# A change to a kernel

A Trainium2 kernel in raw Bass. Each change is traced through the code before it is run; then its result is given, and at the end why.

## The inputs

The reference program's inputs, by name, type and shape:

~~~text
L0_attn_a_hidden_states: float32 [2, 1024, 256]
L0_attn_a_Wq: float32 [256, 256]
L0_attn_a_bq: float32 [256]
L0_attn_a_Wk: float32 [256, 256]
L0_attn_a_bk: float32 [256]
L0_attn_a_Wv: float32 [256, 256]
L0_attn_a_bv: float32 [256]
L0_attn_a_Wo: float32 [256, 256]
L0_attn_a_bo: float32 [256]
L0_attn_b_wq: float32 [256, 256]
L0_attn_b_wk: float32 [256, 64]
L0_attn_b_wv: float32 [256, 64]
L0_attn_b_wo: float32 [256, 256]
L0_ffn_w_gate: float32 [256, 1024]
L0_ffn_w_up: float32 [256, 1024]
L0_ffn_w_down: float32 [1024, 256]
~~~

## The kernel

This version passes the check below. Parts that the changes do not touch are left out, as marked.

~~~python
from contextlib import ExitStack
import concourse.bass as bass
from concourse import mybir
F32 = mybir.dt.float32
BF16 = mybir.dt.bfloat16
ALU = mybir.AluOpType
ACT = mybir.ActivationFunctionType
AX = mybir.AxisListType
P = 128
BATCH, SEQ, D = 2, 1024, 256
TOKENS = BATCH * SEQ
TILES = TOKENS // P
BT = SEQ // P
DK = D // P
HEADS, HD = 32, 8
KV_HEADS = 8
WINDOW = 128
MASK = -10000000000.0
SCALE = 1.0 / float(HD) ** 0.5
EPS = 1e-5
INNER = 1024
BANK = 512
HALF = SEQ // BANK
GH = 4
GPB = HEADS // GH
GROUPS = BATCH * GPB
PARTS = 3
BLOCKS = 6
RUNS = ((0, 3), (3, 2), (5, 1))
ROWS = HD * BLOCKS
PAR = 64
UNITS = HALF * BT
CHUNKS = GH * BT
CPH = CHUNKS // HALF
LAG = 2
SHIFT = 2
TURN = 4
LEAD = CHUNKS - 2 * SHIFT
PRING = 4
CH = TOKENS // BANK
CT = BANK // P
BAND_AT = 7 * P
AREA = 23552
TWO_ONES = (1.0019378662109375, -1.0058441162109375)
VW = 32
def masked_blocks(unit):
    qh, kt = divmod(unit, BT)
    return [(kind, kt + kind - qh * (BANK // P)) for kind in (0, 1)
            if kt + kind < BT and (kt + kind) // (BANK // P) == qh]
def chunk_of(c):
    qh, r = divmod(c, CPH)
    head, qt = divmod(r, BT // HALF)
    return qh, head, qt
SLOTS = GH * UNITS + HALF
S_BANKS = (0, 1, 7)
def slot_of(u, head, ahead=True):
    return 1 + GH * u + head + (u >= TURN) + (u >= BT + TURN and ahead)
def turn_slot(g, qh):
    if qh:
        return GH * TURN + 1
    return 0 if isinstance(g, int) and g == 0 else GH * (BT + TURN) + 2 - SLOTS
MASKED_UNITS = [u for u in range(UNITS) if masked_blocks(u)]
MPG = len(MASKED_UNITS)
def hybrid_kernel(nc, x_in, wq_a, bq_a, wk_a, bk_a, wv_a, bv_a, wo_a, bo_a,
                  wq_b, wk_b, wv_b, wo_b, w_gate, w_up, w_down, out):
    ctx = ExitStack()
    with ctx:
        def sb(name, shape, dt=F32):
            return ctx.enter_context(nc.sbuf_tensor(name, shape, dt))
        def sem(name):
            return ctx.enter_context(nc.semaphore(name))
        def dram(name, shape, dt):
            return nc.dram_tensor(name, shape, dt, kind="Internal").ap()
# ... lines 74 to 112 left out
        def carve(at, shape, dt):
            n = 1
            for size in shape:
                n *= size
            end = at + n * (4 if dt == F32 else 2) // 4
            assert end <= AREA, end
            v = area[:, at:end]
            if dt != F32:
                v = v.bitcast(dt)
            names = "abcd"[:len(shape)]
            return v.rearrange("p (" + " ".join(names) + ") -> p " + " ".join(names),
                               **dict(zip(names, shape))), end
# ... lines 125 to 162 left out
        def xn_of(k, c):
            return xn_b if k == 2 and c >= 2 else xn
        psum = ctx.enter_context(nc.psum_tensor("psum", [P, 8, BANK], F32))
        PV_BANK = 6
# ... lines 167 to 188 left out
        v_ready, v_done = sem("v_ready"), sem("v_done")
# ... lines 190 to 192 left out
        mT_ready, slot_used = sem("mT_ready"), sem("slot_used")
# ... lines 194 to 197 left out
        x_biased, x_attended, x_fed = sem("x_biased"), sem("x_attended"), sem("x_fed")
# ... lines 199 to 201 left out
        QUARTERS = [
            [(0, 0, P), (1, 0, P), (0, 1, P), (1, 1, P)],
            [(0, 0, P), (1, 0, KV_HEADS * HD), (0, 1, P)],
        ]
        PCH = [2 * len(q) for q in QUARTERS]
        PBASE = [0, BATCH * PCH[0]]
        VCH = [BT // 2, 1]
        VBASE = [0, BATCH * VCH[0]]
        V_BANKS = [[(6, 7), (6, 7)], [(4, 4), (7, 7)]]
        ORDER = [[(0, 0), (1, 0), (0, 1), (1, 1), (2, 0), (3, 0), (2, 1), (3, 1)],
                 [(0, 0), (1, 0), (2, 0), (0, 1), (1, 1), (2, 1)]]
        def proj_bank(a, b, i):
            if a == 1 and b == 0:
                return 6 + i % 2
            if a == 1:
                return (0, 1, 2, 0, 1, 0)[i]
            return i % 2 if b else i % 4
        def turned_banks(k, c):
            if k == 2 and c == 3:
                return (0, 1)
            return (2, 3) if (k == 2 and c == 2) or (k % 2 and c == 0) else (6, 7)
        O_BANKS = [(2, 3), (4, 5), (6, 7), (6, 7)]
        SD = 16 * len(RUNS)
        NQ = [len(q) for q in QUARTERS]
        QBASE = [0, BATCH * NQ[0]]
        w_a = [[wqkvo[0], wqkvo[1], wqkvo[2], wqkvo[3]], [wqo_b[0], wkv_b[0], wkv_b[1], wqo_b[1]]]
        STACK_DMAS = 64
        V_EARLY = 2
        V_CHUNKS = [(1, 3, 9, 11, 13, 15), (CPH + 9,)]
        P_CHUNKS = [range(0, CPH, 2), range(CPH + 2, CPH + 8, 2)]
        P_FIRST = [0, HALF + 1]
        def in_feed(a, g, c):
            return a == 1 and isinstance(g, int) and g == 0 and c < CPH
        def max_bank(a, g, c):
            return 6 if in_feed(a, g, c) else 2 + 2 * (c % 2)
        def turn_bank(a, g, qh):
            return 6 if in_feed(a, g, CPH * qh) else S_BANKS[turn_slot(g, qh) % len(S_BANKS)]
        SLOT = [0, 1, 2, 3, 0, 1, 2, 3] + [4, 5, 9, 6, 7, 8]
        def stored(slot, pairs):
            return SD * SLOT[:pairs].count(slot)
        def loads(G, buf):
            return STACK_DMAS // 2 * (G - buf) + STACK_DMAS
        block = ctx.enter_context(nc.Block())
        @block.sync
        def _(sp):
            def load_x(c):
                b, half = divmod(c, HALF)
                sp.dma_start(x[:, c * CT:(c + 1) * CT, :],
                             x_in[b, half * BANK:(half + 1) * BANK].rearrange("(t p) d -> p t d", p=P)
                             ).then_inc(x_loaded[c], 16)
# ... lines 252 to 264 left out
            def load_late_weights():
                for w, src in zip((*wqo_b, *wkv_b), (wq_b, wo_b, wk_b, wv_b)):
                    sp.dma_start(w[:], src.rearrange("(k p) n -> p k n", p=P)).then_inc(w_loaded[1], 16)
                for w, src in ((wg, w_gate), (wu, w_up)):
                    sp.dma_start(w[:], src.rearrange("(k p) n -> p k n", p=P)).then_inc(wf_loaded, 16)
                sp.dma_start(wd[:].rearrange("p (h r) n -> p h r n", h=2),
                             w_down.rearrange("(h p r) n -> p h r n", h=2, r=4)).then_inc(wf_loaded, 16)
# ... lines 272 to 288 left out
            def split_whole(a, b, j):
                sp.wait_ge(lo_done, PBASE[a] + b * PCH[a] + ORDER[a].index((j, 1)) + 1)
# ... lines 291 to 309 left out
            def store_first_stacks():
                for j in range(2):
                    split_whole(0, 0, j)
                    store_rows(0, 0, j, 0, GH * HD, lead_stored)
                sp.wait_ge(lead_stored, 2 * SD)
                load_max_stack(0, 0, 0)
                for j in range(2):
                    store_rows(0, 0, j, GH * HD, P, stacks_stored[SLOT[j]])
# ... lines 318 to 332 left out
            def load_st_rows(a, g, buf):
                for par in range(2):
                    lo = PAR * par
                    qs = (q_stacks, q_stacks_b)[a]
                    sp.dma_start(q_st[lo:lo + ROWS, buf, :, :],
                                 qs[g, par::2].rearrange("a d k t -> (d k) a t")).then_inc(st_loaded[buf], 16)
                    if a == 0:
                        sp.dma_start(k_st[lo:lo + ROWS, buf, :, :],
                                     k_stacks[g, par::2].rearrange("a d k t -> (d k) a t")).then_inc(st_loaded[buf], 16)
                    else:
                        sp.dma_start(k_st[lo:lo + ROWS, buf, 0, :],
                                     k_stacks_b[g].rearrange("d k t -> (d k) t")).then_inc(st_loaded[buf], 16)
            def load_max_stack(a, g, buf):
                if not isinstance(g, int) or g >= 2 or a:
                    sp.wait_ge(max_ready, CHUNKS * (GROUPS * a + g - 1))
                load_max_rows(a, g, buf)
            def load_st_stack(a, g, buf):
                if not isinstance(g, int) or g >= 2 or a:
                    sp.wait_ge(st_ready, GH * UNITS * (GROUPS * a + g - 1))
                load_st_rows(a, g, buf)
# ... lines 353 to 365 left out
            def store_ctx(a, g, qh):
                sp.wait_ge(ctx_copied, HALF * (GROUPS * a + g) + qh + 1)
                sp.dma_start(ctx_rows[a][g, :, :, qh * BANK:(qh + 1) * BANK], ctx_sb[:, qh, :]).then_inc(ctx_stored, 16)
            def group(a, g, buf, first=False, ahead=2):
                if ahead >= 1:
                    load_st_stack(a, g + 1, 1 - buf)
                if ahead >= 2:
                    load_max_stack(a, g + 2, buf)
                if not first:
                    store_ctx(a, g - 1, 1)
                move_max(a, g, buf, 1)
                store_ctx(a, g, 0)
                if ahead >= 1:
                    move_max(a, g + 1, 1 - buf, 0)
            def stored_all(a, batches):
                n = QBASE[a] + batches * NQ[a]
                for i in sorted(set(SLOT[QBASE[a]:n])):
                    sp.wait_ge(stacks_stored[i], stored(i, n))
            def store_inverses(a, b):
                sp.dma_start(sums[:, b, :],
                             ctx_rows[a][b * GPB:(b + 1) * GPB, :, HD, :].rearrange(
                                 "g i (s c) -> g i s c", c=2 * P)).then_inc(sums_loaded, 16)
                sp.wait_ge(isums_ready, BATCH * a + b + 1)
                sp.dma_start(inv_rows[a][b].rearrange("h (s c) -> h s c", c=2 * P),
                             isums[:, b, :]).then_inc(inv_stored, 16)
                sp.wait_ge(inv_stored, 16 * (BATCH * a + b + 1))
            def load_ctx(a, b):
                for c in (HALF * b, HALF * b + 1):
# ... lines 394 to 406 left out
            for a in range(2):
# ... lines 408 to 432 left out
                group(a, GROUPS - 2, 0, ahead=1)
                sp.wait_ge(max_ready, CHUNKS * GROUPS * (a + 1))
                load_ctx(a, 0)
                group(a, GROUPS - 1, 1, ahead=0)
# ... lines 437 to 440 left out
            for c in range(TILES // 2):
                sp.wait_ge(x_fed, 8 + c + 1)
                b, t = divmod(2 * c, BT)
                sp.dma_start(out[b, t * P:(t + 2) * P, :].rearrange("(t p) d -> p t d", p=P),
# ... lines 445 to 447 left out
        def _(pe):
            def norm_transpose(k, c):
                n = 4 * k + c
                if k == 2 and c == 1:
                    pe.wait_ge(rest_done, PBASE[1] + 3)
                if k == 2 and c == 2:
                    pe.wait_ge(hid_done, 32)
                if k == 2 and c == 3:
                    pe.wait_ge(rest_done, PBASE[1] + PCH[1] + 3)
                for tp in range(2):
                    pe.wait_ge(ln_xn, CT * n + 2 * tp + 2)
                    if 2 * n + tp >= 2:
                        pe.wait_ge(ln_evac, 2 * n + tp - 1)
                    for t in range(2):
                        for d in range(DK):
                            mm = pe.transpose(psum[:, turned_banks(k, c)[tp], (t * DK + d) * P:(t * DK + d + 1) * P],
                                              xn_of(k, c)[:, c % 2 * CT + 2 * tp + t, d * P:(d + 1) * P], ident[:])
                    mm.then_inc(ln_tr, 1)
            def project_half(a, b, i):
                j, half = ORDER[a][i]
                w, m, rows = QUARTERS[a][j]
                n = PBASE[a] + b * PCH[a] + i
                if i == 0:
                    pe.wait_ge(w_loaded[1] if a else wqk_loaded, 64 if a else 32)
                pe.wait_ge(ln_evac, 2 * (4 * 2 * a + HALF * b + half) + 2)
                if a == 1 and b == 1 and i < 3:
                    pe.wait_ge(hid_done, 32)
                else:
                    behind = 4 if a == 0 and b == 0 else 2
                    if n >= behind:
                        pe.wait_ge(rest_done, n - behind + 1)
                for k in range(DK):
                    mm = pe.matmul(psum[0:rows, proj_bank(a, b, i), :], w_a[a][w][:, k, m * P:m * P + rows],
                                   xnT[:, k, b * SEQ + half * BANK:b * SEQ + (half + 1) * BANK],
                                   start=(k == 0), stop=(k == DK - 1))
                mm.then_inc(proj_ready, 1)
            def project_v(a, b, v):
                if a == 1:
                    pe.wait_ge(x_fed, 4 + 4 * b)
                elif b == 0 and v == 0:
                    pe.wait_ge(w_loaded[0], 32)
                    pe.wait_ge(ln_evac, 8)
                width = (D, KV_HEADS * HD)[a]
                per = BANK // width
                n = VBASE[a] + b * VCH[a] + v
                if n >= 2:
                    pe.wait_ge(v_done, n - 1)
                for t in range(per):
                    tok = b * SEQ + (v * per + t) * P
                    for k in range(DK):
                        mm = pe.matmul(psum[:, V_BANKS[a][b][v % 2], t * width:(t + 1) * width], xnT[:, k, tok:tok + P],
                                       w_a[a][2][:, k, :], start=(k == 0), stop=(k == DK - 1))
                mm.then_inc(v_ready, 1)
            def max_scores(a, g, buf, c):
                qh, head, qt = chunk_of(c)
                tile, n = qh * (BT // HALF) + qt, CHUNKS * (GROUPS * a + g) + c
                if c == 0:
                    pe.wait_ge(max_loaded[buf], loads(GROUPS * a + g, buf))
                    if in_feed(a, g, c):
                        pe.wait_ge(rest_done, PBASE[1] + PCH[1])
                if not isinstance(g, int) or n >= 2:
                    pe.wait_ge(max_used, n if in_feed(a, g, c) else n - 1)
                for half in (1, 0):
                    lo = PAR * half
                    mm = pe.matmul(psum[:, max_bank(a, g, c) + half, :],
                                   q_max[lo:lo + ROWS, buf, head, tile * P:(tile + 1) * P],
                                   k_max_b[lo:lo + ROWS, buf, :] if a else k_max[lo:lo + ROWS, buf, head, :],
                                   start=True, stop=True)
                mm.then_inc(max_ready, 1)
            def turn_max(a, g, qh):
                n = HALF * (GROUPS * a + g) + qh
                pe.wait_ge(mparts_ready, n + 1)
                slot = SLOTS * (GROUPS * a + g) + turn_slot(g, qh)
                if slot >= len(S_BANKS):
                    pe.wait_ge(slot_used, slot - len(S_BANKS) + 1)
                bank = psum[:, turn_bank(a, g, qh), :].bitcast(BF16)
                pe.transpose(bank[0:CPH * PARTS, 0:P], mparts[:, qh].rearrange("p a c i -> p (a c i)"),
                             ident_bf[:]).then_inc(mT_ready, 1)
            def scores(a, g, buf, u, head, ahead):
# ... lines 527 to 532 left out
                if slot >= len(S_BANKS):
                    pe.wait_ge(slot_used, slot - len(S_BANKS) + 1)
                lo = PAR * (head % 2)
                pe.matmul(psum[:, S_BANKS[slot % len(S_BANKS)], :],
# ... lines 537 to 539 left out
            def times_v(a, g, buf, u, part, ahead):
                qh, kt = divmod(u, BT)
                if part == 0:
                    if a == 1 and u in MASKED_UNITS:
                        pe.wait_ge(masked, MPG * g + MASKED_UNITS.index(u) + 1)
                    else:
                        pe.wait_ge(slot_used, SLOTS * (GROUPS * a + g) + slot_of(u, GH - 1, ahead) + 1)
                    if u == 0:
                        pe.wait_ge(vaug_ready, GROUPS * a + g + 1)
# ... lines 549 to 555 left out
                if part == 1:
                    mm.then_inc(pv_done, 1)
            def group(a, g, buf, first=False, ahead=True):
                for u in range(UNITS):
                    if u == TURN:
                        turn_max(a, g, 1)
                    if u == BT + TURN and ahead:
                        turn_max(a, g + 1, 0)
                    if not ahead and BT <= u < BT + CT:
                        project_tile(a, u - BT)
                    v = (u - LAG) % UNITS
                    of = (a, g, buf, v) if u >= LAG else (a, g - 1, 1 - buf, v)
                    for step in range(2):
                        scores(a, g, buf, u, 2 * step, ahead)
                        c = LEAD + 2 * u + step
                        if c < CHUNKS:
                            max_scores(a, g, buf, c)
                        elif ahead:
                            max_scores(a, g + 1, 1 - buf, c - CHUNKS)
                        if u < LAG and first:
                            scores(a, g, buf, u, 2 * step + 1, ahead)
                        elif v % BT:
                            scores(a, g, buf, u, 2 * step + 1, ahead)
                            times_v(*of, step, ahead or u < LAG)
                        else:
                            if step:
                                times_v(*of, 0, ahead or u < LAG)
                                times_v(*of, 1, ahead or u < LAG)
                            scores(a, g, buf, u, 2 * step + 1, ahead)
            def project_tile(a, tile):
                c, t = divmod(tile, 4)
                pair = t // 2
                if t == 0:
                    pe.wait_ge(ctxn_ready, 4 * a + c + 1)
                if c == 3 and t % 2 == 0:
                    pe.wait_ge(x_attended, 8 * a + 4 + pair + 1)
                for m in range(DK):
                    mm = pe.matmul(psum[:, O_BANKS[c][pair], t % 2 * D:(t % 2 + 1) * D],
                                   ctxn[:, c % 2, m, t * P:(t + 1) * P], w_a[a][3][:, m, :],
                                   start=(m == 0), stop=(m == DK - 1))
                if t % 2:
                    mm.then_inc(o_ready, 1)
            def project_out(a, c):
                for t in range(4):
                    project_tile(a, 4 * c + t)
            def gate_up(f, c, h, leading=()):
                pe.wait_ge(ln_evac, 2 * (4 * (2 * f + 1) + c) + 2)
                for r in range(4):
                    n = 32 * f + 8 * c + 4 * h + r
                    cols = slice(h * 4 * P + r, (h + 1) * 4 * P, 4)
                    for w, base, done in ((wg, 0, gate_ready), (wu, 2, up_ready)):
                        if n >= 2:
                            pe.wait_ge(hid_done, n - 1)
                        for k in range(DK):
                            mm = pe.matmul(psum[:, base + r % 2, :], w[:, k, cols],
                                           xnT[:, k, c * BANK:(c + 1) * BANK], start=(k == 0), stop=(k == DK - 1))
                        mm.then_inc(done, 1)
                    if leading:
                        max_scores(1, 0, 0, leading[r])
            def down(f, c, first=0, last=INNER // P - 1, leading=()):
                half = INNER // P // 2
                pe.wait_ge(sparse_done, 8 * f + 2 * c + last // half + 1)
                if f == 0 and c == 2 and first == 0:
                    pe.wait_ge(v_done, VBASE[1] + VCH[1])
                for pair in range(2):
                    if c and first == 0:
                        pe.wait_ge(x_fed, 8 * f + 2 * (c - 1) + pair + 1)
                    for t in range(2):
                        tok = (2 * pair + t) * P
                        to = psum[:, 4 + pair, t * D:(t + 1) * D]
                        for i in range(first, last + 1):
                            mm = pe.matmul(to, hid[:, c % 2, i, tok:tok + P], wd[:, i, :],
                                           start=(i == 0 and (c < 3 or t == 0)), stop=(i == INNER // P - 1),
                                           skip_group_check=(c == 3))
                        if t == 1 and last == INNER // P - 1:
                            mm.then_inc(down_ready, 1)
                        if leading:
                            max_scores(1, 0, 0, leading[2 * pair + t])
            def attend(a):
                if a == 0:
                    pe.wait_ge(rest_done, PCH[0])
                else:
                    pe.wait_ge(ln_evac, 2 * (4 * 2 + 2) + 2)
                    pe.wait_ge(rest_done, PBASE[1] + PCH[1] + 3)
                    pe.wait_ge(x_fed, 8)
                for c in range(CPH * a, LEAD):
                    if a == 1 and c == CPH + 1:
                        norm_transpose(2, 3)
                        turn_max(a, 0, 0)
                    if c in P_CHUNKS[a]:
                        project_half(a, 1, P_FIRST[a] + P_CHUNKS[a].index(c))
                    if c in V_CHUNKS[a]:
                        v = (0 if a else V_EARLY) + V_CHUNKS[a].index(c)
                        project_v(a, 1 if a else v // VCH[0], v % VCH[a])
                    if a == 0 and c == CPH + 3:
                        pe.wait_ge(rest_done, BATCH * PCH[a])
                        pe.wait_ge(v_done, BATCH * VCH[a])
                        turn_max(a, 0, 0)
                    max_scores(a, 0, 0, c)
                pe.wait_ge(rest_done, PBASE[a] + BATCH * PCH[a])
                pe.wait_ge(v_done, VBASE[a] + BATCH * VCH[a])
                group(a, 0, 0, first=True)
                for i in range(0, (GROUPS - 2) // 2):
                    group(a, 2 * i + 1, 1)
                    group(a, 2 * i + 2, 0)
                group(a, GROUPS - 1, 1, ahead=False)
                for u in range(UNITS - LAG, UNITS):
                    for part in range(2):
                        times_v(a, GROUPS - 1, 1, u, part, False)
# ... lines 665 to 675 left out
            for a in range(2):
# ... lines 677 to 694 left out
                if a == 0:
# ... lines 696 to 698 left out
                        project_half(1, 0, i)
                    gate_up(a, 2, 1)
                    norm_transpose(2, 1)
                    for i in range(3, PCH[1]):
                        project_half(1, 0, i)
                    project_v(1, 0, 0)
                    gate_up(a, 3, 0)
                    down(a, 2, leading=range(0, 4))
                    gate_up(a, 3, 1, leading=range(4, 8))
                    down(a, 3, last=INNER // P // 2 - 1, leading=range(8, 12))
                    norm_transpose(2, 2)
                    for i in range(3):
                        project_half(1, 1, i)
                    down(a, 3, first=INNER // P // 2, leading=range(12, 16))
                else:
                    down(a, 1)
                    gate_up(a, 2, 1)
                    gate_up(a, 3, 0)
                    gate_up(a, 3, 1)
                    down(a, 2)
# ... lines 719 to 721 left out
        def _(act):
            def norm(k, c):
                n, lo = 4 * k + c, c % 2 * CT
                act.wait_ge(ln_mv, n + 1)
                if n == 0:
                    act.wait_ge(const_ready, 1)
                act.activation(std[:, lo:lo + CT], mv[:, lo:lo + CT, 1], ACT.Sqrt, bias=eps[:]).then_inc(ln_sd, 1)
            def copy_transposed(k, c):
                n = 4 * k + c
                for tp in range(2):
                    act.wait_ge(ln_tr, 2 * n + tp + 1)
                    act.copy(xnT[:, :, (c * CT + 2 * tp) * P:(c * CT + 2 * tp + 2) * P].rearrange(
                        "p d (t c) -> p d t c", t=2),
                        psum[:, turned_banks(k, c)[tp], :].rearrange("p (t d c) -> p d t c", t=2, d=DK)
                    ).then_inc(ln_evac, 1)
# ... lines 737 to 757 left out
            def middle(a, b, i):
                j, half = ORDER[a][i]
                w, m, rows = QUARTERS[a][j]
                n, s = PBASE[a] + b * PCH[a] + i, QBASE[a] + b * NQ[a] + j
                act.wait_ge(rest_done, n + 1)
                act.copy(parts[SLOT[s]][0:rows, 1, half * BANK:(half + 1) * BANK],
                         resid[a][0:rows, n % 2, :]).then_inc(mid_done, 1)
            def split_step(a, b, i):
                if i < PCH[a]:
                    high(a, b, i)
                if i:
                    middle(a, b, i - 1)
            def exps(a, g, u, ahead):
                G = GROUPS * a + g
                if not isinstance(g, int) or UNITS * G + u >= PRING:
                    act.wait_ge(pv_done, UNITS * G + u - PRING + 1)
                for head in range(GH):
                    act.wait_ge(st_ready, GH * (UNITS * G + u) + head + 1)
                    act.activation(probs[:, u % PRING, head, :],
                                   psum[:, S_BANKS[slot_of(u, head, ahead) % len(S_BANKS)], :], ACT.Exp,
                                   scale=SCALE).then_inc(slot_used, 1)
            def copy_turned(a, g, qh):
                n = HALF * (GROUPS * a + g) + qh
                act.wait_ge(mT_ready, n + 1)
                if not isinstance(g, int) or n >= 2:
                    act.wait_ge(mrow_stored, 16 * (n - 1))
                bank = psum[:, turn_bank(a, g, qh), :].bitcast(BF16)
                act.copy(mT[:, qh, :], bank[0:CPH * PARTS, 0:P]).then_inc(slot_used, 1)
            def copy_ctx(a, g, qh):
                n = HALF * (GROUPS * a + g) + qh
                act.wait_ge(pv_done, UNITS * (GROUPS * a + g) + (qh + 1) * BT)
                if not isinstance(g, int) or n >= 2:
                    act.wait_ge(ctx_stored, 16 * (n - 1))
                act.copy(ctx_sb[:, qh, :], psum[:, PV_BANK, :]).then_inc(ctx_copied, 1)
            def group(a, g, first=False, ahead=True):
                for u in range(UNITS):
                    if u == LAG and not first:
                        copy_ctx(a, g - 1, 1)
                    if u == BT + LAG:
                        copy_ctx(a, g, 0)
                    if u == TURN:
                        copy_turned(a, g, 1)
                    if u == BT + TURN and ahead:
                        copy_turned(a, g + 1, 0)
                    if first and a == 1 and u == BT:
                        stacks_out(a)
                    exps(a, g, u, ahead)
# ... lines 805 to 820 left out
            def stacks_out(a):
                n = QBASE[a] + BATCH * NQ[a]
                for i in sorted(set(SLOT[n - NQ[a]:n])):
                    act.wait_ge(stacks_stored[i], stored(i, n))
            def attend(a):
                if a == 0:
                    copy_turned(a, 0, 0)
                    stacks_out(a)
                group(a, 0, first=True)
                with act.Fori(0, (GROUPS - 2) // 2) as i:
                    group(a, 2 * i + 1)
                    group(a, 2 * i + 2)
                group(a, GROUPS - 1, ahead=False)
                norm(2 * a + 1, 0)
                copy_ctx(a, GROUPS - 1, 1)
# ... lines 836 to 855 left out
            for a in range(2):
# ... lines 857 to 882 left out
                silu_and_size(a, 3, 1)
                if a == 0:
                    norm(2, 2)
                    copy_transposed(2, 2)
                    for i in range(3):
                        split_step(1, 1, i)
                    norm(2, 3)
                    copy_transposed(2, 3)
                    copy_turned(1, 0, 0)
                    for i in range(3, PCH[1] + 1):
                        split_step(1, 1, i)
        @block.vector
        def _(dve):
            def measure(k, c):
                n, lo = 4 * k + c, c % 2 * CT
                if k == 0:
                    dve.wait_ge(x_loaded[c], 16)
                elif k % 2:
                    dve.wait_ge(x_attended, 8 * (k // 2) + 2 * (c + 1))
                else:
                    dve.wait_ge(x_fed, 2 * (c + 1))
                if n >= 2:
                    dve.wait_ge(ln_xn, CT * (n - 1))
                for t in range(CT):
                    ins = dve.bn_stats(stats[:, lo + t, :], x[:, c * CT + t, :])
                ins.then_inc(ln_stats, 1)
                dve.wait_ge(ln_stats, n + 1)
                for t in range(CT):
                    ins = dve.bn_aggr(mv[:, lo + t, :], stats[:, lo + t, :])
                ins.then_inc(ln_mv, 1)
            def scale(k, c):
                n, lo = 4 * k + c, c % 2 * CT
                dve.wait_ge(ln_sd, n + 1)
                if k == 2 and c == 2:
                    dve.wait_ge(stacks_stored[9], SD)
                dve.reciprocal(rstd[:, lo:lo + CT], std[:, lo:lo + CT]).then_inc(ln_rstd, 1)
                dve.wait_ge(ln_rstd, n + 1)
                for t in range(CT):
                    if n >= 2 and t % 2 == 0:
                        dve.wait_ge(ln_tr, 2 * (n - 2) + t // 2 + 1)
                    dve.tensor_scalar(xn_of(k, c)[:, lo + t, :], x[:, c * CT + t, :], mv[:, lo + t, 0:1],
                                      rstd[:, lo + t:lo + t + 1], ALU.subtract, ALU.mult).then_inc(ln_xn, 1)
            def norm(k, c):
                measure(k, c)
                scale(k, c)
            def copy_v(a, b, v):
                dve.wait_ge(v_ready, VBASE[a] + b * VCH[a] + v + 1)
                bank = psum[:, V_BANKS[a][b][v % 2], :]
                if a == 0:
                    dve.tensor_tensor(
                        vsb[:, b * GPB:(b + 1) * GPB, 2 * v:2 * v + 2, :].rearrange("p g k c -> p k g c"),
                        bank.rearrange("p (k g c) -> p k g c", k=2, g=GPB),
                        bv_rows[:].rearrange("p (o g c) -> p o g c", o=1, g=GPB).to_broadcast((P, 2, GPB, GH * HD)),
                        ALU.add).then_inc(v_done, 1)
                else:
                    dve.tensor_copy(
                        vsb[:, b * GPB:(b + 1) * GPB, :, 0:HD].rearrange("p g k c -> p k g c"),
                        bank.rearrange("p (k g c) -> p k g c", k=BT, g=GPB)).then_inc(v_done, 1)
            def rest(a, b, i):
                j, half = ORDER[a][i]
# ... lines 943 to 955 left out
            def low(a, b, i):
                j, half = ORDER[a][i]
                w, m, rows = QUARTERS[a][j]
                n, s = PBASE[a] + b * PCH[a] + i, QBASE[a] + b * NQ[a] + j
                dve.wait_ge(mid_done, n + 1)
                dve.tensor_tensor(parts[SLOT[s]][0:rows, 2, half * BANK:(half + 1) * BANK],
                                  resid[a][0:rows, n % 2, :],
                                  parts[SLOT[s]][0:rows, 1, half * BANK:(half + 1) * BANK],
                                  ALU.subtract).then_inc(lo_done, 1)
            def split_step(a, b, i):
                if i < PCH[a]:
                    rest(a, b, i)
                if i:
                    low(a, b, i - 1)
            def maxima(a, g, c):
                qh, head, qt = chunk_of(c)
                r = c % CPH
                G = GROUPS * a + g
                col = (head % 2) * (CPH // 2) + (head // 2) * (BT // HALF) + qt
                if r == 0 and (not isinstance(g, int) or G >= 1):
                    dve.wait_ge(mparts_ready, HALF * (G - 1) + qh + 1)
                dve.wait_ge(max_ready, CHUNKS * G + c + 1)
                bank = max_bank(a, g, c)
                slot = psum[:, bank:bank + 2, :].rearrange("p b c -> p (b c)")
                if a == 0:
                    dve.tensor_reduce(mneg[:, qh, col:col + 1], slot, AX.X, ALU.max, negate=True).then_inc(max_used, 1)
                else:
                    if not isinstance(g, int) or c >= 2 or g:
                        dve.wait_ge(max_used, CHUNKS * G + c - 1)
                    dve.sem_inc(max_started, 1)
                    at = BAND_AT - P * (qh * (BT // HALF) + qt)
                    dve.tensor_tensor_reduce(band_out[:, c % 2, :], slot, band[:, at:at + SEQ], 1.0, -3.0e38,
                                             ALU.add, ALU.max, mneg[:, qh, col:col + 1]).then_inc(max_used, 1)
            def group(a, g):
                for c in range(CHUNKS):
                    maxima(a, g + 1, c)
            def invert_sums(a, b):
                dve.wait_ge(sums_loaded, 16 * (BATCH * a + b + 1))
                dve.reciprocal(isums[:, b, :], sums[:, b, :]).then_inc(isums_ready, 1)
            def divide_ctx(a, c):
                dve.wait_ge(ctx_loaded[c % 2], 64 * (2 * a + c // 2 + 1))
                dve.tensor_tensor(ctxn[:, c % 2], ctxn[:, c % 2], inv[:, c % 2], ALU.mult).then_inc(ctxn_ready, 1)
            def add_attention(a, c):
                for pair in range(2):
                    n = 2 * c + pair
                    dve.wait_ge(o_ready, 8 * a + n + 1)
                    xs = x[:, 2 * n:2 * n + 2, :].rearrange("p t d -> p (t d)")
                    dve.tensor_tensor(xs, psum[:, O_BANKS[c][pair], :], xs, ALU.add).then_inc(x_attended, 1)
            def gated_product(f, c, h, r):
                n = 4 * (8 * f + 2 * c + h) + r
                if c >= 2 and h == 0 and r == 0:
                    dve.wait_ge(down_ready, 8 * f + 2 * (c - 1))
                dve.wait_ge(up_ready, n + 1)
                dve.wait_ge(silu_done, n + 1)
                dve.tensor_tensor(hid[:, c % 2, 4 * h + r, :], psum[:, 2 + r % 2, :], gated[:, r % 2, :],
                                  ALU.mult).then_inc(hid_done, 1)
            def hidden(f, c, h, follower=None, begun=0, leading=(), between=(), splits=(), scaled=()):
                n0 = 8 * f + 2 * c + h
                for r in range(begun, 4):
                    gated_product(f, c, h, r)
                    if between:
                        maxima(1, 0, between[r])
                dve.wait_ge(mag_done, 4 * (n0 + 1))
                if n0:
                    dve.wait_ge(tally2_done, 4 * n0)
                for lo, w0, w1 in ((0, 0, 3), (1, 3, 5), (2, 5, 6)):
                    k = w1 - w0
                    dve.tensor_tensor(wins[:, w0:w1, :], mag[:, lo:lo + 1, :].to_broadcast((P, k, BANK)),
                                      mag[:, lo + 1:4, :], ALU.is_ge).then_inc(wins_done, 1)
                dve.wait_ge(wins_done, 3 * (n0 + 1))
                if follower:
                    gated_product(f, *follower, 0)
                if leading:
                    maxima(1, 0, leading[0])
                if n0:
                    dve.wait_ge(sparse_done, n0)
                for r, (i, j, op) in enumerate(((0, 1, ALU.add), (3, 4, ALU.add), (5, 1, ALU.subtract),
                                                (2, 4, ALU.add))):
                    dve.tensor_tensor(tally[:, r, :], wins[:, i, :], wins[:, j, :], op).then_inc(tally_done, 1)
                if follower:
                    gated_product(f, *follower, 1)
                if leading:
                    maxima(1, 0, leading[1])
                if splits:
                    split_step(1, 0, splits[0])
                if scaled:
                    scale(*scaled)
                for r, (i, op) in enumerate(((2, ALU.add), (0, ALU.subtract), (3, ALU.subtract), (5, ALU.add))):
                    dve.wait_ge(tally_done, 4 * n0 + r + 1)
                    dve.tensor_tensor(tally2[:, r, :], tally[:, r, :], wins[:, i, :], op).then_inc(tally2_done, 1)
                if leading:
                    maxima(1, 0, leading[2])
                if splits:
                    split_step(1, 0, splits[1])
                for r, (need, op) in enumerate(((2.0, ALU.is_ge), (1.0, ALU.is_ge), (0.0, ALU.is_ge),
                                                (1.0, ALU.is_le))):
                    dve.wait_ge(tally2_done, 4 * n0 + r + 1)
                    ins = dve.scalar_tensor_tensor(out=hid[:, c % 2, 4 * h + r, :], in0=tally2[:, r, :], scalar=need,
                                                   in1=hid[:, c % 2, 4 * h + r, :], op0=op, op1=ALU.mult)
                ins.then_inc(sparse_done, 1)
                if leading:
                    maxima(1, 0, leading[3])
                for i in splits[2:]:
                    split_step(1, 0, i)
            def add_down(f, c, leading=()):
                for pair in range(2):
                    if leading:
                        maxima(1, 0, leading[2 * pair])
                    dve.wait_ge(down_ready, 8 * f + 2 * c + pair + 1)
                    xs = x[:, 4 * c + 2 * pair:4 * c + 2 * pair + 2, :]
                    dve.tensor_tensor(xs, psum[:, 4 + pair, :].rearrange("p (t d) -> p t d", t=2), xs,
                                      ALU.add).then_inc(x_fed, 1)
                    if leading:
                        maxima(1, 0, leading[2 * pair + 1])
            def attend(a):
                for c in range(CPH * a, CHUNKS):
                    maxima(a, 0, c)
                    if a == 1 and c == CPH:
                        scale(2, 3)
                    if c in P_CHUNKS[a] or c - 2 in P_CHUNKS[a]:
                        split_step(a, 1, P_FIRST[a] + (c - P_CHUNKS[a][0]) // 2)
                    if c - 1 in V_CHUNKS[a]:
                        v = (0 if a else V_EARLY) + V_CHUNKS[a].index(c - 1)
                        copy_v(a, 1 if a else v // VCH[0], v % VCH[a])
                group(a, 0)
                with dve.Fori(0, GPB // 2) as i:
                    group(a, 2 * i + 1)
                    group(a, 2 * i + 2)
                invert_sums(a, 0)
                with dve.Fori(GPB // 2, (GROUPS - 2) // 2) as i:
                    group(a, 2 * i + 1)
                    group(a, 2 * i + 2)
                divide_ctx(a, 0)
                divide_ctx(a, 1)
# ... lines 1090 to 1102 left out
            for a in range(2):
# ... lines 1104 to 1128 left out
                if a == 0:
                    measure(2, 1)
                    split_step(1, 0, 0)
                    scale(2, 1)
                    split_step(1, 0, 1)
                    split_step(1, 0, 2)
                    hidden(a, 2, 1, splits=range(3, PCH[1] + 1))
                    copy_v(1, 0, 0)
                    hidden(a, 3, 0, leading=range(0, 4))
                    add_down(a, 2)
                    measure(2, 2)
                    hidden(a, 3, 1, between=range(4, 8), leading=range(8, 12), scaled=(2, 2))
                    for i in range(3):
                        split_step(1, 1, i)
                    add_down(a, 3, leading=range(12, 16))
                    measure(2, 3)
                else:
                    hidden(a, 2, 1, follower=(3, 0))
                    hidden(a, 3, 0, begun=2, follower=(3, 1))
                    hidden(a, 3, 1, begun=2)
                    add_down(a, 2)
                    add_down(a, 3)
        @block.gpsimd
        def _(pool):
# ... lines 1153 to 1160 left out
            def extend_v(a, g, buf):
                G = GROUPS * a + g
                if not isinstance(g, int) or g >= 2:
                    pool.wait_ge(pv_done, UNITS * (G - 1))
                if isinstance(g, int) and g < 2:
                    pool.wait_ge(v_done, VBASE[a] + (g + 1) * VCH[a])
                pool.wait_ge(vaug_set, a + 1)
                src = vsb[:, g, :, 0:(GH * HD, HD)[a]]
# ... lines 1169 to 1173 left out
            def split_max(a, g, qh):
                G = GROUPS * a + g
                n = HALF * G + qh
                pool.wait_ge(max_used, CHUNKS * G + CPH * (qh + 1))
                if not isinstance(g, int) or n >= 2:
                    pool.wait_ge(mT_ready, n - 1)
                def view(t):
                    return t[:, qh, :].rearrange("p (a i) -> p a i", a=2)
# ... lines 1182 to 1193 left out
            def mask_probs(a, g, u, ahead):
                pool.wait_ge(slot_used, SLOTS * (GROUPS * a + g) + slot_of(u, GH - 1, ahead) + 1)
                pool.sem_inc(mask_started, 1)
                for kind, tile in masked_blocks(u):
                    v = probs[:, u % PRING, :, tile * P:(tile + 1) * P]
                    if kind == 0:
                        ins = pool.affine_select(out=v, in_=v, compare_op=ALU.is_ge, fill=0.0, base=0,
                                                 pattern=[[0, GH], [-1, P]], channel_multiplier=1)
                    else:
                        ins = pool.affine_select(out=v, in_=v, compare_op=ALU.is_gt, fill=0.0, base=0,
                                                 pattern=[[0, GH], [1, P]], channel_multiplier=-1)
                ins.then_inc(masked, 1)
            def group(a, g, buf, ahead=True):
                for u in range(UNITS):
                    if u == SHIFT:
                        split_max(a, g, 1)
                    if u == BT + SHIFT and ahead:
                        split_max(a, g + 1, 0)
                    if a == 1 and u in MASKED_UNITS:
                        mask_probs(a, g, u, ahead)
                    if u == 6 and ahead:
                        extend_v(a, g + 1, 1 - buf)
            def make_band():
                pool.memset(band[:], MASK).then_inc(const_step, 1)
                pool.wait_ge(const_step, 2)
                pool.affine_select(out=band[:], in_=band[:], compare_op=ALU.is_ge, fill=0.0, base=WINDOW - BAND_AT,
                                   pattern=[[1, 15 * P]], channel_multiplier=-1).then_inc(const_step, 1)
                pool.wait_ge(const_step, 3)
                pool.affine_select(out=band[:], in_=band[:], compare_op=ALU.is_gt, fill=0.0, base=BAND_AT,
                                   pattern=[[-1, 15 * P]], channel_multiplier=1).then_inc(const_step, 1)
# ... lines 1224 to 1245 left out
_INS = ["L0_attn_a_hidden_states", "L0_attn_a_Wq", "L0_attn_a_bq", "L0_attn_a_Wk", "L0_attn_a_bk", "L0_attn_a_Wv",
        "L0_attn_a_bv", "L0_attn_a_Wo", "L0_attn_a_bo", "L0_attn_b_wq", "L0_attn_b_wk", "L0_attn_b_wv",
        "L0_attn_b_wo", "L0_ffn_w_gate", "L0_ffn_w_up", "L0_ffn_w_down"]
_OUTS = [((2, 1024, 256), "float32")]
def kernel(**inputs):
# ... lines 1251 to 1256 left out
    for name in _INS:
        a = _np.ascontiguousarray(inputs[name])
        arrays[f"in_{name}_dram"] = a
        args.append(nc.dram_tensor(f"in_{name}_dram", a.shape, _mybir.dt.from_np(a.dtype), kind="ExternalInput").ap())
    for i, (shape, dtype) in enumerate(_OUTS):
        dt = _mybir.dt.from_np(_np.dtype(dtype))
        args.append(nc.dram_tensor(f"out_{i}_dram", shape, dt, kind="ExternalOutput").ap())
# ... lines 1264 to 1267 left out
~~~

## The check

Each version is built for the chip and then run in the instruction-level simulator with its race detector on. The run must end, and the outputs must be finite and agree with the reference within bounds. A version can fail by a data race, a semaphore race, a deadlock, NaN or inf, wrong values, a read of memory that it has not written, or a refusal by the build. The simulator fills memory that was never written with NaN and refuses most reads of bytes that still belong to an earlier tile.

## Change 1, to the kernel above

~~~diff
--- before.py
+++ after.py
@@ -207,7 +207,7 @@
         PBASE = [0, BATCH * PCH[0]]
         VCH = [BT // 2, 1]
         VBASE = [0, BATCH * VCH[0]]
-        V_BANKS = [[(6, 7), (6, 7)], [(4, 4), (7, 7)]]
+        V_BANKS = [[(6, 7), (6, 7)], [(4, 4), (6, 6)]]
         ORDER = [[(0, 0), (1, 0), (0, 1), (1, 1), (2, 0), (3, 0), (2, 1), (3, 1)],
                  [(0, 0), (1, 0), (2, 0), (0, 1), (1, 1), (2, 1)]]
         def proj_bank(a, b, i):
@@ -227,15 +227,16 @@
         w_a = [[wqkvo[0], wqkvo[1], wqkvo[2], wqkvo[3]], [wqo_b[0], wkv_b[0], wkv_b[1], wqo_b[1]]]
         STACK_DMAS = 64
         V_EARLY = 2
-        V_CHUNKS = [(1, 3, 9, 11, 13, 15), (CPH + 9,)]
-        P_CHUNKS = [range(0, CPH, 2), range(CPH + 2, CPH + 8, 2)]
+        FEED = 20
+        V_CHUNKS = [(1, 3, 9, 11, 13, 15), ()]
+        P_CHUNKS = [range(0, CPH, 2), range(FEED + 2, FEED + 5)]
         P_FIRST = [0, HALF + 1]
         def in_feed(a, g, c):
-            return a == 1 and isinstance(g, int) and g == 0 and c < CPH
+            return a == 1 and isinstance(g, int) and g == 0 and c < FEED
         def max_bank(a, g, c):
             return 6 if in_feed(a, g, c) else 2 + 2 * (c % 2)
         def turn_bank(a, g, qh):
-            return 6 if in_feed(a, g, CPH * qh) else S_BANKS[turn_slot(g, qh) % len(S_BANKS)]
+            return 3 if in_feed(a, g, CPH * qh) else S_BANKS[turn_slot(g, qh) % len(S_BANKS)]
         SLOT = [0, 1, 2, 3, 0, 1, 2, 3] + [4, 5, 9, 6, 7, 8]
         def stored(slot, pairs):
             return SD * SLOT[:pairs].count(slot)
@@ -481,7 +482,7 @@
                                    xnT[:, k, b * SEQ + half * BANK:b * SEQ + (half + 1) * BANK],
                                    start=(k == 0), stop=(k == DK - 1))
                 mm.then_inc(proj_ready, 1)
-            def project_v(a, b, v):
+            def project_v(a, b, v, tiles=None):
                 if a == 1:
                     pe.wait_ge(x_fed, 4 + 4 * b)
                 elif b == 0 and v == 0:
@@ -492,12 +493,13 @@
                 n = VBASE[a] + b * VCH[a] + v
                 if n >= 2:
                     pe.wait_ge(v_done, n - 1)
-                for t in range(per):
+                for t in tiles or range(per):
                     tok = b * SEQ + (v * per + t) * P
                     for k in range(DK):
                         mm = pe.matmul(psum[:, V_BANKS[a][b][v % 2], t * width:(t + 1) * width], xnT[:, k, tok:tok + P],
                                        w_a[a][2][:, k, :], start=(k == 0), stop=(k == DK - 1))
-                mm.then_inc(v_ready, 1)
+                if not tiles or tiles[-1] == per - 1:
+                    mm.then_inc(v_ready, 1)
             def max_scores(a, g, buf, c):
                 qh, head, qt = chunk_of(c)
                 tile, n = qh * (BT // HALF) + qt, CHUNKS * (GROUPS * a + g) + c
@@ -563,6 +565,10 @@
                         turn_max(a, g + 1, 0)
                     if not ahead and BT <= u < BT + CT:
                         project_tile(a, u - BT)
+                    if first and a == 1 and u < LAG:
+                        project_v(1, 1, 0, tiles=range(CT * u, CT * (u + 1)))
+                    if first and u == LAG:
+                        pe.wait_ge(v_done, VBASE[a] + BATCH * VCH[a])
                     v = (u - LAG) % UNITS
                     of = (a, g, buf, v) if u >= LAG else (a, g - 1, 1 - buf, v)
                     for step in range(2):
@@ -610,8 +616,8 @@
                             mm = pe.matmul(psum[:, base + r % 2, :], w[:, k, cols],
                                            xnT[:, k, c * BANK:(c + 1) * BANK], start=(k == 0), stop=(k == DK - 1))
                         mm.then_inc(done, 1)
-                    if leading:
-                        max_scores(1, 0, 0, leading[r])
+                        if leading and leading[2 * r + base // 2] is not None:
+                            max_scores(1, 0, 0, leading[2 * r + base // 2])
             def down(f, c, first=0, last=INNER // P - 1, leading=()):
                 half = INNER // P // 2
                 pe.wait_ge(sparse_done, 8 * f + 2 * c + last // half + 1)
@@ -629,7 +635,7 @@
                                            skip_group_check=(c == 3))
                         if t == 1 and last == INNER // P - 1:
                             mm.then_inc(down_ready, 1)
-                        if leading:
+                        if leading and leading[2 * pair + t] is not None:
                             max_scores(1, 0, 0, leading[2 * pair + t])
             def attend(a):
                 if a == 0:
@@ -637,11 +643,11 @@
                 else:
                     pe.wait_ge(ln_evac, 2 * (4 * 2 + 2) + 2)
                     pe.wait_ge(rest_done, PBASE[1] + PCH[1] + 3)
-                    pe.wait_ge(x_fed, 8)
-                for c in range(CPH * a, LEAD):
-                    if a == 1 and c == CPH + 1:
+                    pe.wait_ge(slot_used, SLOTS * GROUPS + 1)
+                for c in range(FEED * a, LEAD):
+                    if a == 1 and c == FEED + 1:
+                        pe.wait_ge(x_fed, 8)
                         norm_transpose(2, 3)
-                        turn_max(a, 0, 0)
                     if c in P_CHUNKS[a]:
                         project_half(a, 1, P_FIRST[a] + P_CHUNKS[a].index(c))
                     if c in V_CHUNKS[a]:
@@ -653,7 +659,6 @@
                         turn_max(a, 0, 0)
                     max_scores(a, 0, 0, c)
                 pe.wait_ge(rest_done, PBASE[a] + BATCH * PCH[a])
-                pe.wait_ge(v_done, VBASE[a] + BATCH * VCH[a])
                 group(a, 0, 0, first=True)
                 for i in range(0, (GROUPS - 2) // 2):
                     group(a, 2 * i + 1, 1)
@@ -702,14 +707,15 @@
                     for i in range(3, PCH[1]):
                         project_half(1, 0, i)
                     project_v(1, 0, 0)
-                    gate_up(a, 3, 0)
-                    down(a, 2, leading=range(0, 4))
-                    gate_up(a, 3, 1, leading=range(4, 8))
-                    down(a, 3, last=INNER // P // 2 - 1, leading=range(8, 12))
+                    gate_up(a, 3, 0, leading=(None,) * 7 + (0,))
+                    down(a, 2, leading=range(1, 5))
+                    gate_up(a, 3, 1, leading=range(5, 13))
+                    down(a, 3, last=INNER // P // 2 - 1, leading=(None, 13, 14, 15))
                     norm_transpose(2, 2)
                     for i in range(3):
                         project_half(1, 1, i)
-                    down(a, 3, first=INNER // P // 2, leading=range(12, 16))
+                    turn_max(1, 0, 0)
+                    down(a, 3, first=INNER // P // 2, leading=range(16, 20))
                 else:
                     down(a, 1)
                     gate_up(a, 2, 1)
@@ -886,9 +892,9 @@
                     copy_transposed(2, 2)
                     for i in range(3):
                         split_step(1, 1, i)
+                    copy_turned(1, 0, 0)
                     norm(2, 3)
                     copy_transposed(2, 3)
-                    copy_turned(1, 0, 0)
                     for i in range(3, PCH[1] + 1):
                         split_step(1, 1, i)
         @block.vector
@@ -1012,9 +1018,11 @@
             def hidden(f, c, h, follower=None, begun=0, leading=(), between=(), splits=(), scaled=()):
                 n0 = 8 * f + 2 * c + h
                 for r in range(begun, 4):
+                    if between and between[2 * r] is not None:
+                        maxima(1, 0, between[2 * r])
                     gated_product(f, c, h, r)
-                    if between:
-                        maxima(1, 0, between[r])
+                    if between and between[2 * r + 1] is not None:
+                        maxima(1, 0, between[2 * r + 1])
                 dve.wait_ge(mag_done, 4 * (n0 + 1))
                 if n0:
                     dve.wait_ge(tally2_done, 4 * n0)
@@ -1053,7 +1061,7 @@
                     ins = dve.scalar_tensor_tensor(out=hid[:, c % 2, 4 * h + r, :], in0=tally2[:, r, :], scalar=need,
                                                    in1=hid[:, c % 2, 4 * h + r, :], op0=op, op1=ALU.mult)
                 ins.then_inc(sparse_done, 1)
-                if leading:
+                if leading[3:]:
                     maxima(1, 0, leading[3])
                 for i in splits[2:]:
                     split_step(1, 0, i)
@@ -1068,12 +1076,15 @@
                     if leading:
                         maxima(1, 0, leading[2 * pair + 1])
             def attend(a):
-                for c in range(CPH * a, CHUNKS):
+                for c in range(FEED * a, CHUNKS):
                     maxima(a, 0, c)
-                    if a == 1 and c == CPH:
+                    if a == 1 and c == FEED:
                         scale(2, 3)
-                    if c in P_CHUNKS[a] or c - 2 in P_CHUNKS[a]:
-                        split_step(a, 1, P_FIRST[a] + (c - P_CHUNKS[a][0]) // 2)
+                    if a == 1 and c == CHUNKS - 1:
+                        copy_v(1, 1, 0)
+                    each = P_CHUNKS[a].step
+                    if c in P_CHUNKS[a] or c - each in P_CHUNKS[a]:
+                        split_step(a, 1, P_FIRST[a] + (c - P_CHUNKS[a][0]) // each)
                     if c - 1 in V_CHUNKS[a]:
                         v = (0 if a else V_EARLY) + V_CHUNKS[a].index(c - 1)
                         copy_v(a, 1 if a else v // VCH[0], v % VCH[a])
@@ -1134,13 +1145,13 @@
                     split_step(1, 0, 2)
                     hidden(a, 2, 1, splits=range(3, PCH[1] + 1))
                     copy_v(1, 0, 0)
-                    hidden(a, 3, 0, leading=range(0, 4))
+                    hidden(a, 3, 0, between=(None,) * 7 + (0,), leading=range(1, 5))
                     add_down(a, 2)
                     measure(2, 2)
-                    hidden(a, 3, 1, between=range(4, 8), leading=range(8, 12), scaled=(2, 2))
+                    hidden(a, 3, 1, between=range(5, 13), leading=range(13, 16), scaled=(2, 2))
                     for i in range(3):
                         split_step(1, 1, i)
-                    add_down(a, 3, leading=range(12, 16))
+                    add_down(a, 3, leading=range(16, 20))
                     measure(2, 3)
                 else:
                     hidden(a, 2, 1, follower=(3, 0))
~~~

### Trace

1. Hunks in order.
- V_BANKS: layer 1, batch 1 V projection moves from bank 7 to bank 6.
- FEED=20; V_CHUNKS[1] empty; P_CHUNKS[1]=22,23,24; in_feed covers c<20; turn_bank for (1,0,0) moves from 6 to 3.
- project_v gains `tiles`; v_ready increments on the last tile only.
- PE group: project_v(1,1,0) at u=0,1; the v_done wait moves to u==LAG.
- gate_up, down: new `leading` indexing, None allowed.
- PE attend(1): entry wait on slot_used replaces x_fed, loop starts at 20, x_fed wait at c=21, turn_max removed.
- PE main: chunks 0..19 redistributed; turn_max(1,0,0) placed before the second down(0,3).
- ACT: copy_turned(1,0,0) moves before norm(2,3).
- DVE hidden, attend, main: maxima redistributed; scale(2,3) at c=20; copy_v(1,1,0) at c=31.

Constants: CHUNKS=32, CPH=16, LEAD=28, SLOTS=66, GROUPS=8, PBASE[1]=16, PCH[1]=6, VBASE[1]=8. Deciding lines in high, rest, scores, times_v, extend_v, split_max, load_max_rows and silu_and_size are partly left out.

2. Chunk order. PE issues 0, 1-4, 5-12, 13-15, 16-19, 20-27, then 28-31 in group. DVE issues 0, 1-4, 5-12, 13-15, 16-19, 20-31. Both are gapless, so the max_ready and max_used counts hold. `leading[3:]` of range(13,16) is empty, so no index error. Step 1 gives split_step indices 3,4,5,6 at c=22..25, and `low` for 5 runs at i=6.

3. Deadlock around chunk 0? In gate_up(0,3,0), n=24..27, chunk 0 follows the up matmul of r=3. It waits `rest_done >= 22`, raised by the splits inside hidden(0,2,1), ahead of hidden(0,3,0) on DVE. max_loaded depends on lo_done from the same splits. DVE maxima(0) comes after gated_product r=3, whose up_ready precedes chunk 0. No cycle. Bank 6/7 was last read by copy_v(1,0,0)? V_BANKS[1][0] is 4, so no; rest of project 5 reads bank 7 and is covered by rest_done 22.

4. gate_up(0,3,1), n=28..31. PE: gate0, ch5, up0, ch6, gate1, ch7, up1, ch8, gate2 (hid_done>=29). DVE: max5, gp0, max6, max7, gp1, max8. ch6 waits max_used for max5, which needs ch5 only. gp0 needs up0, issued before ch6. ch7 needs max6, after gp0. gate2 needs gp0. Last: ch12 after up3; DVE gp3, max12. Every wait points backward in a consistent order.

5. down(0,3,last=3) waits sparse_done>=7 and x_fed>=5,6 from add_down(0,2), earlier on DVE. ch13 waits max12; ch14 and ch15 wait max13 and max14 inside hidden(0,3,1). max13 needs ch13 only. norm_transpose(2,2) waits hid_done>=32 and ln_xn from scale(2,2), which follows max14; ch15 precedes it on PE and needs only max14. Closed.

6. turn_max(1,0,0), n=16. It waits mparts_ready>=17, which split_max raises after `max_used >= 256+16`, that is max15, inside hidden(0,3,1). The slot is 528, so the wait is slot_used>=526, met in layer 0. Is bank 3 free? Earlier users: up matmuls read by gated_product (hid_done>=32 waited at norm_transpose(2,2)), and the transposes of (2,2) tp=1 read by copy_transposed(2,2). project_half(1,1,0) waits `ln_evac >= 2*(8+2+half)+2` = 22 for half 0, which counts both copies of n=10. proj_bank for i=0..2 is 0,1,2. Bank 3 is free.

7. ACT copy_turned(1,0,0) follows split_step(1,1,0..2). These need proj_ready, issued before turn_max, and rest_done from DVE split_steps, which come after hidden(0,3,1). turn_max needs nothing from norm(2,3). No exps lie between the old and new place, so slot_used reaches 529 with this copy. PE attend waits 66*8+1=529 before chunk 21 writes banks 4,5 or chunk 20 writes banks 2,3. Bank 3 is guarded; bank 2 is guarded by rest_done>=25.

8. maxima(1,0,16) has r=0, qh=1: waits mparts_ready>=2*7+2=16, guarding mneg[:,1]. Met in layer 0. Second down: ch16 waits max15; ch17 follows down_ready 7 and waits max16 in add_down; DVE: max16, down_ready 7, max17, max18, down_ready 8, max19. PE: ch17, matmuls, ch18 (max17), matmuls with down_ready 8, ch19 (max18). No cycle.

9. Chunk 20: n=276, waits max_used>=275, writes banks 2,3. Chunk 21 writes 4,5 after `x_fed >= 8`, so the add_down reads are finished. At c=21 norm_transpose(2,3) needs scale(2,3), which follows maxima 20; chunk 20 was issued before it. Banks 0,1 are guarded by rest_done>=25. scale(2,3) needs ln_sd from ACT norm(2,3), after copy_turned and measure(2,3); closed.

10. project_half(1,1,3..5) at c=22,23,24, banks 0,1,0. i=3, half 1: ln_evac>=24 covers both copies out of banks 0,1. n=25,26,27 wait rest_done>=24,25,26. i=5 writes bank 0; rest_done 26 is rest of n=25, the reader of bank 0. That rest runs after maxima 22, whose chunk is already issued. DVE low(i-1) needs ACT middle(i-1), which needs rest(i-1), earlier. resid parity n%2: rest(n+2) follows low(n) on DVE as before. rest_done>=28 comes after maxima 24; closed.

11. project_v(1,1,0) into bank 6, width 64, per=8, tiles 0-3 then 4-7. n=9, waits x_fed>=8 and v_done>=8. Last reader of bank 6: maxima 19. Chunk 27 waits max_used>=282, beyond 276, and precedes these matmuls on PE, so the write is ordered. xnT chunk 3 is covered by the ln_evac>=24 wait. Each tile opens with start=True; per the Trainium skill, PSUM, first_mm clears bits and keeps data, so finished tiles survive. v_ready increments once, as `tiles[-1] == 7`.

12. copy_v at c=31 waits v_ready>=10. PE u=0: tiles 0-3, ch28, ch29; u=1: tiles 4-7, ch30, ch31. Scores at u=0,1 need st_loaded and the moved maxima of qh=0, not DVE beyond max29. At u=2 PE waits v_done>=10 before times_v writes PV_BANK 6 in step 1 (v=0). The read of bank 6 is thus ordered before the PV write. Previously bank 7 was a score bank; bank 6 is not. For a=0 the wait v_done>=8 at u=2 was already met at c=19.

13. Pool: extend_v(1,0) waits v_done>=9; extend_v(1,1) waits v_done>=10 at u==6, after mask_probs of earlier units and split_max(1,0,1), needing max31. copy_v follows max31 directly and needs only v_ready. No cycle. copy_v writes vsb groups 4..7, late; extend_v(1,0) reads group 0, a disjoint range. vsb readers from layer 0 finished long before, behind x_fed.

14. Does the removed v_done wait matter for aliased SBUF? If the probs ring or stacks are carved over xnT or wkv_b, exps at u=0,1 would now overlap project_v's reads of xnT. The carve lines 125-162 are left out, so the printed lines show no such overlap. exps(u=0) waits a pv_done count met in layer 0, and st_ready, and tiles 4-7 are issued after u=0 scores; this stays an open possibility.

15. Slots: turn_slot 0 no longer uses bank 0; slot 3 uses bank 0, waits slot_used>=529, and rest_done>=28 guards banks 0,1. Bank 7 (slot 2) last read by maxima 19, ordered by step 11.

16. Weighing: no deadlock or unordered access follows from the printed lines. The riskiest new access is project_v into bank 6 just before PV accumulation, closed by `pe.wait_ge(v_done, VBASE[a] + BATCH * VCH[a])` at u==LAG. Residual risk is hidden SBUF aliasing, step 14. The forecast is a pass.

Verdict before the run: it passes the check (chance of passing: 66 in 100).

### Result

The version failed with a data race.

~~~text
PsumBankConflict: PSUM bank conflict (core 0): PE WRITE(psum) and the earlier DVE READ(psum) both use PSUM bank 3, partitions 0-31, and nothing orders them: the earlier instruction is DVE instruction #977 and engine PE is only synchronized with DVE instructions through #976.
Prior Instruction I-18851 : DVE TENSOR_TENSOR_REDUCE_ADD_MAX out=[dt.float32@xn_set:[[2048, 128], [1, 1024]], dt.float32@mneg_set+2:[[32, 128], [1, 1]]] in=[dt.float32@psum_set+1024:[[4096, 128], [1, 1024]], dt.float32@band_set+640:[[1920, 128], [1, 1024]], -300000000000000000000000000000000000000, 1] isa_opcode=174 verify=True op_name=TENSOR_TENSOR_REDUCE_ADD_MAX rd1_en=True subdim=0 shape=CustomDveShape.TTSS imm2=0.0 row=1 perf_max=0 stateful=False 
Current Instruction I-8181 :  PE Matmult wait:S[slot_used]>=1071 out=[dt.bfloat16@psum_set+3072:[[8192, 48], [1, 128]]] in=[dt.bfloat16@ident_bf_set:[[128, 128], [1, 128]], dt.bfloat16@mparts_set+48:[[96, 128], [1, 48]]] start_tensor_calc=True stop_tensor_calc=True is_transpose=True tile_size=(128, 64) tile_position=(0, 0)  update:S[mT_ready]++1
~~~

## Trying a fix

The PE instruction waits `slot_used` >= 1071. GROUPS is 16, so 66*16 + 17 = 1073 is the slot of `turn_max(1, 0, 1)`, and 1073 - 3 + 1 = 1071. Its output offset 3072 is bank 3. The DVE read, offset 1024 (banks 2 and 3), `mneg` column 2 and band offset 640, is `maxima(1, 1, 2)`. Before the transpose at u=4, chunk 3 of that group waits only for maxima 1 (#976), so #977 is unordered. Raising `in_feed` to `c < FEED` set this off: `turn_bank` tests chunk `CPH * qh`, and 16 < 20 now catches qh=1, formerly bank 7. Step 1 moved only (1, 0, 0). A repair must return qh=1 to its slot bank. Narrowing `in_feed` would break chunks 16 to 19, so `turn_bank`, shared by writer and reader, is the place.

~~~diff
--- before.py
+++ after.py
@@ -237,5 +237,5 @@
             return 6 if in_feed(a, g, c) else 2 + 2 * (c % 2)
         def turn_bank(a, g, qh):
-            return 3 if in_feed(a, g, CPH * qh) else S_BANKS[turn_slot(g, qh) % len(S_BANKS)]
+            return 3 if qh == 0 and in_feed(a, g, 0) else S_BANKS[turn_slot(g, qh) % len(S_BANKS)]
         SLOT = [0, 1, 2, 3, 0, 1, 2, 3] + [4, 5, 9, 6, 7, 8]
         def stored(slot, pairs):
~~~

With qh=1, `turn_slot` is 17 and 17 % 3 = 2 selects bank 7, which the 1071 wait guards through slot 1070, as before the change. `copy_turned` follows through the same function. The early turn for qh=0 keeps bank 3, released by the `slot_used` wait for 1057. No count or space total moves. A hidden fault in later PV accumulation or left-out SBUF aliasing remains possible, but the run had already passed `project_v` and its wait, so a pass is likely. Chance of passing: 88 in 100.

The patched version passed the check.

The run confirms that with the qh=1 turn off bank 3 the check reports no further race, deadlock or wrong value; it does not say how the patched version behaves on a chip, where it was not run. The patch cures the fault. It keeps the wider feed and the early qh=0 turn in bank 3, and gives up no overlap. Returning qh=1 to its slot bank was not the only possible repair, as "must" said: with bank 3 kept, a `max_used` wait that puts this transpose after `maxima(1, 1, 2)`, and a `slot_used` wait that puts chunk 4's write after `copy_turned(1, 0, 1)`, would also order these accesses (not run).

## Why change 1 failed

The rule is stated by the message and by the Trainium skill, PSUM: accesses of two engines to one bank and quadrant must be ordered. On a chip, by that page, the pair can raise `PSUM_COLLISION` and return wrong reads, and the transpose can overwrite unread scores (not run). Before the change 16 < `CPH` was false, so this turn took its slot's bank, the one that its `slot_used` wait frees.

The trace in hindsight. Step 6 checked only `turn_max(1,0,0)`, and no step visited `turn_max(a, g, 1)` at `u == TURN`, where `in_feed` had to be evaluated again for chunk `CPH * 1`.

Step 7's "66*8+1" takes GROUPS as 8, as the constants say; that is false: GPB=8 and GROUPS=16. Corrected values:
- Step 6: n=32, mparts_ready 33, max_used 528, slot 1056, slot_used 1054.
- Steps 7 and 15: 1057, not 529.
- Step 8: 32.
- Step 9: n=532, wait 531.
- Step 11: 538 against 532.
- Step 13: groups 8 to 15.

The orderings argued in those steps survive the recount. Step 16 is false in saying that no unordered access follows from the printed lines: the race follows from `turn_bank`, `max_bank` and the `max_used` wait, all printed. Step 15 is also wrong that turn_slot 0 "no longer uses bank 0": in layer 1 that turn used bank 6 before the change. The overlap left open in step 14 concerns lines that the patched version keeps, and its simulator run reported no such race.

To carry over. When the bound inside a shared predicate such as `in_feed` changes, evaluate every caller for every argument, here `turn_bank` at both values of qh. Then check that each resulting PSUM bank is one that the instruction's waits, or earlier waits on its engine, actually free.
